# A change to a kernel

A Trainium2 kernel in Tile. Each change is traced through the code before it is run; then its result is given, and at the end why.

## The inputs

From the reference program:

~~~python
kernel_name = 'mk_gnn_preln_d1_gnn_r8_07dfc9'
def setup_inputs(seed: int=0):
    np.random.seed(seed)
    _w = jnp.asarray
    def _rec_inputs():
        import jax
        import jax.numpy as jnp
        _gk = jax.random.key(seed)
        x = -8.776e-05 + 1 * jax.random.normal(jax.random.fold_in(_gk, 1), (2500, 256), jnp.float32)
        src = jax.random.randint(jax.random.fold_in(_gk, 2), (80000,), 0, 2500, jnp.int32)
        dst = jax.random.randint(jax.random.fold_in(_gk, 3), (80000,), 0, 2500, jnp.int32)
        _o = jnp.argsort(dst, stable=True)
        src = src[_o]
        dst = dst[_o]
        return (x, src, dst)
    x, src, dst = _rec_inputs()
    def _L0_gnn_setup():
        import jax, jax.numpy as jnp
        import numpy as np
        N = 2500
        E = 40000
        DIN = 256
        DOUT = 256
        L = 3
        def _edge_conv(x, src, dst, W, b):
            xi = x[dst]
            xj = x[src]
            m = jnp.concatenate([xi, xj - xi], axis=-1) @ W + b
            s = jax.ops.segment_sum(m, dst, num_segments=N)
            cnt = jax.ops.segment_sum(jnp.ones((dst.shape[0],), m.dtype), dst, num_segments=N)
            return s / jnp.maximum(cnt, 1.0)[:, None]
        key = jax.random.key(seed)
        ks = jax.random.split(key, 4 + 2 * L)
        x = jax.random.normal(ks[0], (N, DIN), dtype=jnp.float32)
        edge_index = jax.random.randint(ks[1], (2, E), 0, N, dtype=jnp.int64)
        scale = 0.05
        inp = {'x': x, 'edge_index': edge_index}
        din = DIN
        for l in range(L):
            inp[f'W{l}'] = jax.random.normal(ks[2 + l], (2 * din, DOUT), dtype=jnp.float32) * scale
            inp[f'b{l}'] = jnp.zeros((DOUT,), dtype=jnp.float32)
            din = DOUT
        cat_dim = DIN + L * DOUT
        inp['Wf'] = jax.random.normal(ks[2 + L], (cat_dim, DOUT), dtype=jnp.float32) * scale
        inp['bf'] = jnp.zeros((DOUT,), dtype=jnp.float32)
        return inp
    _L0_gnn_all = _L0_gnn_setup()
    _L0_gnn_in = {k: v for k, v in _L0_gnn_all.items() if k in ('W0', 'b0', 'W1', 'b1', 'W2', 'b2', 'Wf', 'bf')}
    del _L0_gnn_all
    return {'x': x, 'src': src, 'dst': dst, 'L0_gnn_W0': _L0_gnn_in['W0'], 'L0_gnn_b0': _L0_gnn_in['b0'], 'L0_gnn_W1': _L0_gnn_in['W1'], 'L0_gnn_b1': _L0_gnn_in['b1'], 'L0_gnn_W2': _L0_gnn_in['W2'], 'L0_gnn_b2': _L0_gnn_in['b2'], 'L0_gnn_Wf': _L0_gnn_in['Wf'], 'L0_gnn_bf': _L0_gnn_in['bf']}
~~~

## The kernel

This version passes the check below. Parts that the changes do not touch are left out, as marked.

~~~python
from contextlib import ExitStack
import concourse.bass as bass
import concourse.tile as tile
from concourse import mybir
from concourse.masks import make_identity
from concourse._compat import with_exitstack
F32 = mybir.dt.float32
I32 = mybir.dt.int32
AF = mybir.ActivationFunctionType
OP = mybir.AluOpType
PSUM = bass.MemoryType.PSUM
DRAM = bass.MemoryType.DRAM
@with_exitstack
def general(ctx: ExitStack, tc: tile.TileContext, x, src, dst, Ws, bs, Wf, bf, out):
    nc = tc.nc
    P = 128
    N, D = x.shape
    E = src.shape[0]
    NT = (N + P - 1) // P
    NP = NT * P
    LAST = N - (NT - 1) * P
    L = len(Ws)
    DC = D // P
    NCH = E // P
    J = 5
    NB = NCH // J
    EB = J * P
    G = 512
    NG = NP // G
    TG = G // P
    KL = 5
    CELLS = NP * NP
    BIG = 4096.0
    assert E == NCH * P and NCH == NB * J and NP % G == 0 and NT % KL == 0 and EB < BIG
    assert CELLS + EB < 2 ** 24
    const = ctx.enter_context(tc.tile_pool(name="const", bufs=1))
    dram = ctx.enter_context(tc.tile_pool(name="dram", bufs=1, space=DRAM))
    ps_big = ctx.enter_context(tc.tile_pool(name="ps_big", bufs=2, space=PSUM))
    ps_one = ctx.enter_context(tc.tile_pool(name="ps_one", bufs=1, space=PSUM))
    ps_mix = ctx.enter_context(tc.tile_pool(name="ps_mix", bufs=2, space=PSUM))
    work = ctx.enter_context(tc.tile_pool(name="work", bufs=2))
    at = dram.tile([CELLS + EB, 1], F32, name="at")
    build = ctx.enter_context(ExitStack())
    bpool = build.enter_context(tc.tile_pool(name="build", bufs=1))
    bwork = build.enter_context(tc.tile_pool(name="bwork", bufs=3))
    src_i = bpool.tile([P, NCH], I32, name="src_i")
    dst_i = bpool.tile([P, NCH], I32, name="dst_i")
    nc.sync.dma_start(src_i, src.rearrange("(p c) -> p c", p=P))
    nc.scalar.dma_start(dst_i, dst.rearrange("(p c) -> p c", p=P))
    ZW = 5120
    zeros = bpool.tile([P, ZW], F32, name="zeros")
# ... lines 52 to 56 left out
    ident = const.tile([P, P], F32, name="ident")
    make_identity(nc, ident)
    ones = const.tile([P, 1], F32, name="ones")
    nc.vector.memset(ones, 1.0)
    acc = const.tile([P, NT, D], F32, name="acc")
# ... lines 62 to 67 left out
    def row_of(v, name):
        t = const.tile([P, D], F32, name=name)
        nc.scalar.dma_start(t, bass.AP(tensor=v.tensor, offset=v.offset, ap=[[0, P], [1, D]]))
        return t
    wf_sb = const.tile([P, (L + 1) * DC, D], F32, name="wf_sb")
# ... lines 73 to 75 left out
    for l in range(L):
        w = const.tile([P, 2 * DC, D], F32, name=f"w{l}")
# ... lines 78 to 80 left out
    order = bpool.tile([P, EB], I32, name="order")
    nc.gpsimd.iota(order, pattern=[[1, EB]], base=0, channel_multiplier=-1)
    spare_i = bpool.tile([P, J], I32, name="spare_i")
    nc.gpsimd.iota(spare_i, pattern=[[P, J]], base=CELLS, channel_multiplier=1)
    spare = bpool.tile([P, J], F32, name="spare")
    nc.vector.tensor_copy(spare, spare_i)
    weight = bpool.tile([P, J, EB], F32, name="weight")
# ... lines 88 to 90 left out
    key = bpool.tile([P, NCH], F32, name="key")
    nc.vector.scalar_tensor_tensor(key, src_i, float(NP), dst_i, op0=OP.mult, op1=OP.add)
    past = bpool.tile([P, NB, J], F32, name="past")
# ... lines 94 to 97 left out
    def behind(d):
        for o in latest:
            tc.add_manual_dep(d.ins, o.ins.name,
                              mybir.DependencyInfo(mybir.DependencyClass.Sync, mybir.DependencyReason.DATA),
                              reason="the same cells")
    def count_block(b):
        row = ps_big.tile([P, 2, G], F32, name="big").rearrange("p a n -> p (a n)")
# ... lines 105 to 107 left out
        found = bwork.tile([P, J], F32, name="found")
        for j in range(J):
            c = b * J + j
            junk = bwork.tile([P, EB], F32, name="junk", bufs=1)
            nc.vector.scalar_tensor_tensor(junk, row[:, :EB], key[:, c:c + 1], weight[:, j, :],
                                           op0=OP.is_equal, op1=OP.mult, accum_out=found[:, j:j + 1])
        cell = bwork.tile([P, J], F32, name="cell")
        nc.vector.scalar_tensor_tensor(cell, found, BIG, past[:, b, :], op0=OP.is_lt, op1=OP.mult)
        cell_i = bwork.tile([P, J], I32, name="cell_i")
# ... lines 117 to 127 left out
    h = [const.tile([P, NT, D], F32, name=f"h{i}") for i in range(2)]
    hT = const.tile([P, DC, NP], F32, name="hT")
    def take(l, t):
        ht = h[l % 2][:, t, :]
        pt = ps_one.tile([P, DC, P], F32, name="pt")
# ... lines 133 to 135 left out
        pf = ps_one.tile([P, D], F32, name="pf")
# ... lines 137 to 143 left out
    def normalize(t):
        stats = work.tile([P, 6], F32, name="stats")
        nc.vector.bn_stats(stats, acc[:, t, :])
        mv = work.tile([P, 2], F32, name="mv")
        nc.vector.bn_aggr(mv, stats)
        rs = work.tile([P, 1], F32, name="rs")
# ... lines 150 to 152 left out
        n = work.tile([P, D], F32, name="n")
# ... lines 154 to 156 left out
    wd = [const.tile([P, DC, D], F32, name=f"wd{l}") for l in range(L)]
# ... lines 158 to 167 left out
    stream = ctx.enter_context(tc.tile_pool(name="stream", bufs=4))
    some = const.tile([P, NT], F32, name="some")
    share = const.tile([P, NT], F32, name="share")
    def group(l, g):
        hl, hn = h[l % 2], h[(l + 1) % 2]
        pa = ps_big.tile([P, 2, G], F32, name="big")
        if l == 0:
            total = work.tile([P, G], F32, name="total")
        for q in range(0, NT, KL):
            a = stream.tile([P, KL, G], F32, name="a")
# ... lines 178 to 187 left out
        agg = work.tile([P, DC, G], F32, name="agg")
        nc.vector.tensor_copy(agg[:, 0, :], pa[:, 0, :])
        nc.scalar.copy(agg[:, 1, :], pa[:, 1, :])
        if l == 0:
            pc = ps_one.tile([P, D], F32, name="pf")
# ... lines 193 to 198 left out
        for s in range(TG):
            t = g * TG + s
            pm = ps_mix.tile([P, 2, D], F32, name="pm")
# ... lines 202 to 207 left out
            m = work.tile([P, D], F32, name="m")
# ... lines 209 to 218 left out
    def __init__(self, tc, engine):
        self.tc, self.engine = tc, engine
    def __getattr__(self, name):
        call = getattr(self.engine, name)
        def ordered(*args, **kwargs):
            return self.tc.keep_in_program_order(call(*args, **kwargs))
        return ordered
DONE = object()
def run(it):
    for _ in it:
        pass
def weave(one, n_one, two, n_two):
    i = j = 0
    while one is not None or two is not None:
        if two is None or (one is not None and i * n_two <= j * n_one):
            if next(one, DONE) is DONE:
                one = None
            i += 1
        else:
            if next(two, DONE) is DONE:
                two = None
            j += 1
def chain(*its):
    for it in its:
        yield from it
@with_exitstack
def by_windows(ctx: ExitStack, tc: tile.TileContext, x, src, dst, Ws, bs, Wf, bf, out, missing):
    nc = tc.nc
    PE, DVE, ACT, POOL, SP = nc.tensor, nc.vector, nc.scalar, nc.gpsimd, nc.sync
    PEo, DVEo, POOLo, ACTo, SPo = (InOrder(tc, e) for e in (PE, DVE, POOL, ACT, SP))
    P = 128
    N, D = x.shape
    E = src.shape[0]
    NT = (N + P - 1) // P
    NP = NT * P
    LAST = N - (NT - 1) * P
    L = len(Ws)
    DC = D // P
    R = E // P
    W = 6
    CH = 2
    S = 8
    CAP = CH * P
    SKIP = 2
    FEW = 112
    EDGES = 56
    SUMS = 8
    PAIRS = 4
    NW = (N - FEW) // W
    NV = NW * W
    WG = (NW + P - 1) // P
    IN_LAST = NW - (WG - 1) * P
    NONE = NP - 1
    NB = NT * W
    N1 = NT * (W - SKIP)
    BW = 4
    TURN = 3
    REP = 2
    AHEAD = 4
    GWS = []
    while sum(GWS) < NW:
        GWS.append(min(80, NW - sum(GWS)))
    G = max(GWS) * W
    GS = 480
    NG = len(GWS)
    Q = NT // 2
    BY_TURNS = [k for b in range(0, NT, 5) for i in (0, 1) for k in range(b + i, b + 5, 2)]
    assert NT == 2 * Q
    PAD = 96
    assert W <= S - 2 and NT * S <= 256
    MORE = 4 - R % 4
    HR = (R + MORE) // 2
# ... lines 291 to 293 left out
    const = ctx.enter_context(tc.tile_pool(name="const", bufs=1))
    dram = ctx.enter_context(tc.tile_pool(name="wdram", bufs=1, space=DRAM))
    wpool = ctx.enter_context(tc.tile_pool(name="wpool", bufs=2))
    first_layer = ctx.enter_context(ExitStack())
    early = first_layer.enter_context(tc.tile_pool(name="early", bufs=1))
    hot = first_layer.enter_context(tc.tile_pool(name="hot", bufs=2))
    head = [ctx.enter_context(ExitStack()) for _ in range(2)]
    ps_z = head[0].enter_context(tc.tile_pool(name="ps_z", bufs=4, space=PSUM, side="right"))
    ps_t = head[1].enter_context(tc.tile_pool(name="ps_t", bufs=2, space=PSUM))
    ps = [head[1].enter_context(tc.tile_pool(name="ps_c", bufs=2, space=PSUM))]
    def bank():
        return ps[-1].tile([P, 512], F32, name="bank")
    acc = const.tile([P, NT, D], F32, name="acc")
    hT = const.tile([P, DC, NP], F32, name="hT")
    zh = const.tile([P, 2, Q * D + 32], F32R, name="zh")
    zl = const.tile([P, 2, Q * D + 32], F32R, name="zl")
    key_m = early.tile([P, NW, CH, REP], BF16, name="key_m")
    key_n = early.tile([P, NW, CH, REP], BF16, name="key_n")
    away = early.tile([P, WG, CAP], BF16, name="away")
    cnt = early.tile([P, NP], BF16, name="cnt")
    share = const.tile([P, NT], F32, name="share")
    brow = const.tile([P, 2, D], F32, name="brow")
    bf_sb = const.tile([P, D], F32, name="bf_sb")
    ones = const.tile([P, 1], F32, name="ones")
    ones_b = const.tile([1, 1], BF16, name="ones_b")
    ident_b = const.tile([P, P], BF16, name="ident_b")
    iota_m = const.tile([P, P], BF16, name="iota_m")
    iota_n = const.tile([P, NB], BF16, name="iota_n")
    deg = const.tile([P, WG, W], F32, name="deg")
    gsum = const.tile([P, WG, W + 2], F32, name="gsum")
    nc_ = const.tile([P, W + 2], F32, name="nc_")
    deg_b = const.tile([P, WG, W], BF16, name="deg_b")
    lim = const.tile([P, WG], F32, name="lim")
    below = const.tile([P, WG], F32, name="below")
    const.tile([P, 16], F32, name="between")
    z_dram = [dram.tile([NP, D], F32, name=f"z_dram{l}") for l in range(L)]
    who = const.tile([P, EDGES], I32, name="who")
    sums = const.tile([P, SUMS, D], F32, name="sums")
    only = const.tile([P, FEW], F32, name="only")
    cnt_few = const.tile([P, FEW], F32R, name="cnt_few")
    mine = const.tile([P, W], F32, name="mine")
    most = const.tile([P, 1], F32, name="most")
# ... lines 336 to 338 left out
    a_dram = [dram.tile([P, NT, GS], BF16, name=f"a_dram{g}") for g in range(NG)]
    apools = [first_layer.enter_context(tc.tile_pool(name="apool0", bufs=1))]
    pre = ctx.enter_context(ExitStack())
    pp = pre.enter_context(tc.tile_pool(name="pre", bufs=1))
    pw = pre.enter_context(tc.tile_pool(name="prework", bufs=2))
    shift = pp.tile([P, P + 1], F32, name="shift")
    ident = shift[:, :P]
    def tile_of(z, t):
        return z[:, t % 2, t // 2 * D:(t // 2 + 1) * D]
    def pair_of(z, q):
        return z[:, :, q * D:(q + 1) * D]
    dst_rows = dst.rearrange("(p c) -> p c", p=P)
    dst_i = pp.tile([P, R], I32, name="dst_i")
# ... lines 352 to 354 left out
    def load_x(queue, a, b):
        queue.dma_start(acc[:, a:min(b, NT - 1), :], xr[:, a:min(b, NT - 1), :])
        if b == NT:
            queue.dma_start(acc[:LAST, NT - 1, :], x[(NT - 1) * P:N, :])
# ... lines 359 to 362 left out
    ws = [None] * L
    wfs = [None] * (L + 1)
    def load_wb(l, queue=SP):
        ws[l] = wpool.tile([P, DC, D], F32, name="wt"), wpool.tile([P, DC, D], F32, name="wb", bufs=1)
        queue.dma_start(ws[l][1], Ws[l][D:2 * D, :].rearrange("(c p) d -> p c d", p=P))
    def load_wt(l, queue=SP):
        queue.dma_start(ws[l][0], Ws[l][0:D, :].rearrange("(c p) d -> p c d", p=P))
    def load_wf(l, queue=SP):
        wfs[l] = wpool.tile([P, DC, D], F32, name="wf", bufs=1)
        queue.dma_start(wfs[l], Wf[l * D:(l + 1) * D, :].rearrange("(c p) d -> p c d", p=P))
# ... lines 373 to 376 left out
    lim_i = pp.tile([P, WG], I32, name="lim_i")
# ... lines 378 to 380 left out
    limr_i = pp.tile([P, WG * P], I32, name="limr_i")
    POOLo.iota(limr_i[:, :NW], pattern=[[W, NW]], base=FEW, channel_multiplier=0)
    POOLo.iota(limr_i[:, NW:], pattern=[[1, WG * P - NW]], base=0, channel_multiplier=0)
    row_i = pp.tile([P, MORE], I32, name="row_i")
    POOLo.iota(row_i, pattern=[[0, MORE]], base=-P, channel_multiplier=1)
    make_identity(nc, ident)
    im_i = pp.tile([P, NT * S], I32, name="im_i")
# ... lines 388 to 390 left out
    nc_i = pp.tile([P, W + 2], I32, name="nc_i")
    POOL.iota(nc_i, pattern=[[-1, W + 2]], base=0, channel_multiplier=0)
    def load_b(l, queue=SP):
        queue.dma_start(brow[PAD:PAD + 1, l % 2, :], bs[l].rearrange("(o d) -> o d", o=1))
# ... lines 395 to 408 left out
    warm = pp.tile([P, 1], F32, name="warm")
    ACTo.activation(warm, ones, AF.Sqrt)
    idle = pp.tile([P, 512], BF16, name="idle")
    DVE.memset(idle, 0.0)
    cold = [0]
    def keep_warm(n):
        cold[0] = n
    def warmed(to):
        for _ in range(cold[0]):
            PEo.matmul(to, idle[:, :P], idle, start=True, stop=True)
        cold[0] = 0
        return to
    limr = pp.tile([P, WG * P], F32, name="limr")
    first = pp.tile([P, 1], F32, name="first")
    after = pp.tile([P, 1], F32, name="after")
    behind = pp.tile([P, WG * P], F32, name="behind")
    pick = pp.tile([P, WG * P], F32R, name="pick")
    dst_r = pp.tile([P, R + MORE], F32R, name="dst_r")
    base = pp.tile([P, 2, WG], F32, name="base")
    unlim = pp.tile([P, WG], F32, name="unlim")
    start_f = pp.tile([P, WG], F32, name="start_f")
    start_i = pp.tile([P, WG], I32, name="start_i")
# ... lines 431 to 433 left out
    longer = [dram.tile([E + CAP, 1], I32, name=f"longer{i}") for i in range(2)]
    rest = pp.tile([1, 2, CAP], I32, name="rest")
    def lengthen():
        for i, of in enumerate((src, dst)):
            DVEo.memset(rest[:, i, :], -i)
            SPo.dma_start(longer[i][0:E, :].rearrange("(p c) o -> p (c o)", p=16),
                          of.rearrange("(p c) -> p c", p=16))
            SPo.dma_start(longer[i][E:, :].rearrange("(p c) o -> p (c o)", p=1), rest[:, i, :])
    def small_numbers():
        DVEo.tensor_copy(iota_m, im_i[:, :P])
        DVEo.tensor_copy(iota_n.rearrange("p (c t) -> p t c", c=W), im_i.rearrange("p (t c) -> p t c", c=S)[:, :, 1:W + 1])
        DVEo.tensor_copy(nc_, nc_i)
    def limits():
        DVEo.tensor_copy(lim, lim_i)
        DVEo.tensor_copy(limr, limr_i)
        DVEo.tensor_scalar(below, lim, -1.0, None, op0=OP.add)
        DVEo.tensor_scalar(unlim, lim, -1.0, 0.5, op0=OP.mult, op1=OP.add)
        DVEo.tensor_scalar(after, row_i[:, 0:1], -1.0, float(2 ** 20), op0=OP.is_ge, op1=OP.mult)
        DVEo.tensor_copy(dst_r[:, :MORE], row_i)
    def find_first():
        DVEo.tensor_copy(first, dst_i[:, 0:1])
        DVEo.memset(first[0:1], -1.0)
    ahead = []
    def find_next():
        ahead.append(warmed(bank()))
        PEo.matmul(ahead[0][:, 0:1], shift[:, 1:], first, start=True, stop=True)
    def find_rows():
        DVEo.tensor_add(after, ahead[0][:, 0:1], after)
        DVEo.tensor_scalar(behind, limr, after, None, op0=OP.is_gt)
        DVEo.scalar_tensor_tensor(pick, limr, first, behind, op0=OP.is_gt, op1=OP.subtract)
    row = pp.tile([P, WG], F32, name="row")
    picked = {}
    def pick_half(i, o):
        pr = picked[i, o] = warmed(bank())
        PEo.matmul(pr[:, :HR], pick[:, i * P:(i + 1) * P], dst_r[:, o * HR:(o + 1) * HR], start=True, stop=True)
    def count_half(i, o):
        pr = picked.pop((i, o))
        junk = pp.tile([P, HR], BF16, name="junk1")
        ACTo.activation(junk, pr[:, :HR], AF.Sign, bias=unlim[:, i:i + 1], accum_out=base[:, o, i:i + 1])
        if o == 0:
            ACTo.copy(row[:, i:i + 1], pr[:, 0:1])
    def search(i, j):
        sl = slice(i, j)
        DVEo.tensor_add(base[:, 0, sl], base[:, 0, sl], base[:, 1, sl])
        DVEo.tensor_scalar(start_f[:, sl], row[:, sl], float(R), float(HR + P * R - MORE), op0=OP.mult, op1=OP.add)
        DVEo.scalar_tensor_tensor(start_f[:, sl], base[:, 0, sl], -0.5, start_f[:, sl], op0=OP.mult, op1=OP.add)
        n = min(j, WG - 1)
        DVEo.tensor_scalar(start_i[:, i:n], start_f[:, i:n], 0.0, float(E - CAP), op0=OP.max, op1=OP.min)
        if j == WG:
            DVEo.tensor_scalar(start_i[:, n:], start_f[:, n:], 0.0, float(E), op0=OP.max, op1=OP.min)
    def get_edges(i):
        es = pp.tile([P, CAP], I32, name=f"es{i}")
        ed = pp.tile([P, CAP], I32, name=f"ed{i}")
        for t, of in ((ed, dst_e), (es, src_e)) if i < WG - 1 else ((ed, longer[1]), (es, longer[0])):
            POOLo.indirect_dma_start(
                out=t, out_offset=None, in_=of,
                in_offset=bass.IndirectOffsetOnAxis(ap=start_i[:, i:i + 1], axis=0))
        edges[i] = es, ed
    parts = {}
    def key_parts(i):
        es, ed = edges[i]
        lo_i = pw.tile([P, CAP], I32, name="lo_i")
        DVEo.tensor_scalar(lo_i, es, P - 1, None, op0=OP.bitwise_and)
        DVEo.tensor_scalar(away[:, i, :], ed, below[:, i:i + 1], 0.0, op0=OP.subtract, op1=OP.max)
        DVEo.scalar_tensor_tensor(away[:, i, P:], away[:, i, P:], float(SKIP + 1), away[:, i, P:],
                                  op0=OP.is_ge, op1=OP.mult)
        parts[i] = [lo_i]
    def few_edges():
        es, ed = edges[WG - 1]
        own = pp.tile([P, EDGES], I32, name="own")
        POOLo.tensor_scalar(who, es[:, :EDGES], -NONE, None, op0=OP.add)
        POOLo.tensor_scalar(own, away[:, WG - 1, :EDGES], 1.0, None, op0=OP.is_equal)
        POOLo.tensor_tensor(who, who, own, op=OP.mult)
        POOLo.tensor_scalar(who, who, NONE, None, op0=OP.add)
    def key_low(i):
        km = pw.tile([P, CAP], F32, name="km")
        ACTo.copy(km, parts[i][0])
        parts[i][0] = km
    def key_high(i):
        es = edges[i][0]
        hi_i = es if i < WG - 1 else pp.tile([P, CAP], I32, name="hi_i")
        DVEo.tensor_scalar(hi_i, es, ~(P - 1), 4, op0=OP.bitwise_and, op1=OP.logical_shift_right)
        kn = pw.tile([P, CAP], F32, name="kn")
        DVEo.scalar_tensor_tensor(kn, away[:, i, :], float(W + 1), hi_i, op0=OP.min, op1=OP.add)
        parts[i].append(kn)
    def key_turn(i):
        pt = bank()
        for q, k in enumerate(parts[i]):
            for j in range(CH):
                PEo.transpose(pt[:, q * CAP + j * P:q * CAP + (j + 1) * P], k[:, j * P:(j + 1) * P], ident)
        parts[i] = pt
    def key_copy(i, q):
        n = min(P, NW - i * P)
        to = (key_m, key_n)[q]
        ACTo.copy(to[:, i * P:i * P + n, :, :].rearrange("p n j r -> p j n r"),
                  parts[i][:, q * CAP:(q + 1) * CAP].rearrange("p (j n) -> p j n", j=CH)[:, :, :n]
                  .unsqueeze(3).to_broadcast([P, CH, n, REP]))
    def degrees(i):
        for q in range(W + 2):
            junk = hot.tile([P, CAP], BF16, name="junk2")
# ... lines 534 to 558 left out
    def shares():
# ... lines 560 to 562 left out
        found = hot.tile([P, 1], F32, name="found")
        last = deg[:, WG - 1, :]
        DVEo.scalar_tensor_tensor(last, last, most, mine, op0=OP.min, op1=OP.mult)
# ... lines 566 to 570 left out
        some = hot.tile([P, NT], F32, name="some")
# ... lines 572 to 576 left out
    mv = pp.tile([P, NT, 2], F32, name="mv")
    rs = pp.tile([P, NT], F32, name="rs")
    off = pp.tile([P, NT], F32, name="off")
    def stats(q):
        t0, t1 = 2 * q, 2 * q + 2
        sts = {}
        for t in range(t0, t1 + 1):
            if t < t1:
                sts[t] = pw.tile([P, 6], F32, name="st", bufs=3)
                DVEo.bn_stats(sts[t], acc[:, t, :])
            if t > t0:
                DVEo.bn_aggr(mv[:, t - 1, :], sts[t - 1])
    def spread(q, p):
        DVEo.tensor_scalar(rs[:, 2 * q:2 * p], mv[:, 2 * q:2 * p, 1], 1e-5, None, op0=OP.add)
    def roots(q, p):
        ACTo.activation(rs[:, 2 * q:2 * p], rs[:, 2 * q:2 * p], AF.Sqrt)
    def scales(q, p):
        t0, t1 = 2 * q, 2 * p
        DVEo.reciprocal(rs[:, t0:t1], rs[:, t0:t1])
        DVEo.scalar_tensor_tensor(off[:, t0:t1], mv[:, t0:t1, 0], -1.0, rs[:, t0:t1], op0=OP.mult, op1=OP.mult)
    def normalize(q):
        for t in (2 * q, 2 * q + 1):
            h = acc[:, t, :]
            if q >= 2:
                POOLo.tensor_scalar(h, h, rs[:, t:t + 1], off[:, t:t + 1], op0=OP.mult, op1=OP.add)
            else:
                ACTo.activation(h, h, AF.Identity, bias=off[:, t:t + 1], scale=rs[:, t:t + 1])
    turned, pz = {}, {}
    def turn(q):
        pt = turned[q] = warmed(ps_t.tile([P, 512], F32, name="turned"))
        for i in range(2):
            for c in range(DC):
                PEo.transpose(pt[:, i * D + c * P:i * D + (c + 1) * P], acc[:, 2 * q + i, c * P:(c + 1) * P], ident)
    def take_turned(q):
        ACTo.activation(hT[:, :, 2 * q * P:(2 * q + 2) * P].rearrange("p c (i n) -> p i c n", i=2),
                        turned.pop(q).rearrange("p (i c n) -> p i c n", i=2, c=DC), AF.Relu)
    def product(q, w):
        to = pz[q, w is wfs[0]] = warmed(ps_z.tile([P, DC * D], F32, name="pz"))
        for i in range(2):
            t = 2 * q + i
            for c in range(DC):
                PEo.matmul(to[:, i * D:(i + 1) * D], hT[:, c, t * P:(t + 1) * P], w[:, c, :],
                           start=(c == 0), stop=(c == DC - 1))
    zf0 = pp.tile([P, D], F32, name="zf0")
    def with_b():
        DVEo.tensor_add(zf0, pz[Q - 1, False][:, D:], brow[:, 0, :])
    def split_high(q):
        t, p = 2 * q, pz[q, False]
        if q == Q - 1:
            ACTo.copy(tile_of(zh, t), p[:, :D])
            ACTo.copy(tile_of(zh, t + 1), zf0)
        else:
            ACTo.copy(pair_of(zh, q), p.rearrange("p (i d) -> p i d", i=2))
    def split_low(q):
        t, p = 2 * q, pz.pop((q, False))
        if q == Q - 1:
            DVEo.tensor_sub(tile_of(zl, t), p[:, :D], tile_of(zh, t).bitcast(F32))
            DVEo.tensor_sub(tile_of(zl, t + 1), zf0, tile_of(zh, t + 1).bitcast(F32))
        else:
            DVEo.tensor_sub(pair_of(zl, q), p.rearrange("p (i d) -> p i d", i=2), pair_of(zh, q).bitcast(F32))
    def first_final(q):
        ACTo.copy(acc[:, 2 * q:2 * q + 2, :], pz.pop((q, True)).rearrange("p (i d) -> p i d", i=2))
    def add_rest(a, b):
        DVEo.tensor_add(acc[:, a:b, :], acc[:, a:b, :], bf_sb.unsqueeze(1).to_broadcast([P, b - a, D]))
        full = min(b, NT - 1)
        POOLo.dma_start(acc[:, a:full, :], xr[:, a:full, :], accum_op=OP.add)
        if b == NT:
            POOLo.dma_start(acc[:LAST, NT - 1, :], x[(NT - 1) * P:N, :], accum_op=OP.add)
    def final(l, *ts):
        po = bank()
        for i, t in enumerate(ts):
            for c in range(DC):
                PEo.matmul(po[:, i * D:(i + 1) * D], hT[:, c, t * P:(t + 1) * P], wfs[l][:, c, :],
                           start=(c == 0), stop=(c == DC - 1))
        for i, t in enumerate(ts):
            DVEo.scalar_tensor_tensor(acc[:, t, :], po[:, i * D:(i + 1) * D], share[:, t:t + 1], acc[:, t, :],
                                      op0=OP.mult, op1=OP.add)
            if l == L:
                n = P if t < NT - 1 else LAST
                SPo.dma_start(out[t * P:t * P + n, :], acc[:n, t, :])
    def group_of(g):
        return FEW + sum(GWS[:g]) * W, GWS[g] * W
    def touched(g):
        c0, n = group_of(g)
        return [t for t in range(NT) if (t + 1) * P > c0 and t * P < c0 + n]
    def new_a(g):
        return apools[g % 2].tile([P, NT, GS], F32R, name="a")
    windows = [(g, s, min(BW, GWS[g] - s)) for g in range(NG) for s in range(0, GWS[g], BW)]
    ones_of = {}
    def compare(b):
# ... lines 667 to 670 left out
        one_m = hot.tile([P, BW * CH, P], BF16, name="one_m", bufs=AHEAD)
        one_n = hot.tile([P, BW, NB + N1], BF16, name="one_n", bufs=AHEAD)
# ... lines 673 to 682 left out
    def counts(b):
        _, s, nb = windows[b]
        one_m, one_n = ones_of.pop(b)
        pb = counted[b] = bank()
        for w in range(nb):
            PEo.matmul(pb[:, w * NB:(w + 1) * NB], one_m[:, w * CH, :], one_n[:, w, :NB], start=True, stop=False)
            PEo.matmul(pb[:, (w + 1) * NB - N1:(w + 1) * NB], one_m[:, w * CH + 1, :], one_n[:, w, NB:],
                       start=False, stop=True)
    def take_counts(b, a):
        _, s, nb = windows[b]
        ACTo.copy(
            a[:, :, s * W:(s + nb) * W].rearrange("p t (w c) -> p t w c", c=W),
            counted.pop(b)[:, :nb * NB].rearrange("p (w c t) -> p t w c", w=nb, c=W))
    def build(g, a):
        bs = [b for b in range(len(windows)) if windows[b][0] == g]
        for i in range(0, len(bs), TURN):
            for b in bs[i:i + TURN]:
                counts(b)
            for b in bs[i:i + TURN]:
                take_counts(b, a)
            for b in bs[i:i + TURN]:
                compare(b + AHEAD)
            yield
    def finish(g, a):
        c0, n = group_of(g)
        if n < GS:
            DVEo.memset(a[:, :, n:].bitcast(F32), 0.0)
        ACTo.copy(a[PAD:PAD + 1, NT - 1, :n], cnt[PAD:PAD + 1, c0:c0 + n])
        gathered(GATHERED[g])
        store_a(g, a)
        yield
    def store_a(g, a):
        if g < alone:
            for t in range(0, NT, 5):
                POOLo.dma_start(a_dram[g][:, t:t + 5, :], a[:, t:t + 5, :].bitcast(F32))
            return
        short = new_a(g + 1).rearrange("p t n -> p (t n)").bitcast(BF16)[:, :NT * GS].rearrange(
            "p (t n) -> p t n", n=GS)
        for t in range(0, NT, 2):
            ACTo.copy(short[:, t:t + 2, :], a[:, t:t + 2, :].bitcast(F32))
        for t in range(0, NT, Q):
            SPo.dma_start(a_dram[g][:, t:t + Q, :], short[:, t:t + Q, :])
    def by_count(g):
        c0, n = group_of(g) if g < NG else (0, FEW)
        for o in range(DC):
            DVEo.tensor_mul(hT[:, o, c0:c0 + n], hT[:, o, c0:c0 + n], cnt[:, c0:c0 + n])
    def keep_nodes(l, a, b):
        to = z_dram[l][a * P:b * P, :].rearrange("(q i p) d -> p i q d", i=2, p=P)
        ways = [(slice(0, 2), 0)] if b - a == 2 else [(i, slice(None)) for i in range(2)]
        def tiles_of(z):
            return z[:, :, a // 2 * D:b // 2 * D].bitcast(F32).rearrange("p i (q d) -> p i q d", d=D)
        for i, q in ways:
            SPo.dma_start(to[:, i, q, :], tiles_of(zh)[:, i, q, :])
        yield
        for i, q in ways:
            POOLo.dma_start(to[:, i, q, :], tiles_of(zl)[:, i, q, :], accum_op=OP.add)
    def gather(l):
        for e in range(EDGES):
            POOLo.indirect_dma_start(
                out=sums[:, e % SUMS, :], out_offset=None, in_=z_dram[l][:, :],
                in_offset=bass.IndirectOffsetOnAxis(ap=who[:, e:e + 1], axis=0),
                **({"compute_op": OP.add} if e >= SUMS else {}))
            yield
    first_gather = [None, 0]
    def gathered(n):
        if first_gather[0] is None:
            first_gather[0] = gather(0)
        while first_gather[1] < n:
            next(first_gather[0], None)
            first_gather[1] += 1
    few_banks = []
    def few_start(l):
        few_banks[:] = bank(), bank()
        for o, pa in enumerate(few_banks):
            for c in range(DC):
                PEo.matmul(pa[:, :FEW], ws[l][0][:, c, o * P:(o + 1) * P], hT[:, c, :FEW], start=(c == 0), stop=False)
            for z in (zh, zl):
                PEo.matmul(pa[:, :FEW], tile_of(z, NT - 1)[:, o * P:(o + 1) * P], cnt_few, start=False, stop=False)
    def few_end():
        n = SUMS
        while n > 1:
            n //= 2
            DVEo.tensor_add(sums[:, :n, :], sums[:, :n, :], sums[:, n:2 * n, :])
        for o, pa in enumerate(few_banks):
            PEo.matmul(pa[:, :FEW], sums[:, 0, o * P:(o + 1) * P], only, start=False, stop=True)
            ACTo.activation(hT[:, o, :FEW], pa[:, :FEW], AF.Relu)
    unit = [None]
    def layer(l, g, a, own, PE=PE, ACT=ACT):
        c0, n = group_of(g)
        pa = ps_agg.tile([P, DC, 512], F32, name="pa")
# ... lines 773 to 777 left out
        for kind, i in units:
            last.update({o: (kind, i, o) for o in (range(DC) if kind == 0 else ways[i][:1])})
        for kind, i in units:
            if kind == 0:
                for o in range(DC):
                    for z in (zh, zl):
                        unit[0] = PE.matmul(pa[:, o, :n], tile_of(z, i)[:, o * P:(o + 1) * P], a[:, i, :n],
                                            start=(i == 0 and z is zh),
                                            stop=(z is zl and last[o] == (kind, i, o)))
            else:
                o, c = ways[i]
                unit[0] = PE.matmul(pa[:, o, :n], ws[l][0][:, c, o * P:(o + 1) * P], hT[:, c, c0:c0 + n],
                                    start=False, stop=(last[o] == (kind, i, o)))
            yield
        ACT.activation(hT[:, :, c0:c0 + n], pa[:, :, :n], AF.Relu)
# ... lines 793 to 795 left out
    acts = {
        "lim": limits, "first": find_first, "next": find_next, "pick": find_rows,
        "long": lengthen,
        "dstr": lambda: ACTo.copy(dst_r[:, MORE:], dst_i),
        "pk": lambda i: pick_half(i // 10, i % 10), "sg": lambda i: count_half(i // 10, i % 10),
        "se": lambda i: search(*((0, 1), (1, WG))[i]), "ge": get_edges,
        "ix": few_edges, "ka": key_parts, "km": key_low, "kb": key_high, "kt": key_turn,
        "k1": lambda i: key_copy(i, 0), "k2": lambda i: key_copy(i, 1),
        "io": small_numbers, "ws": lambda: DVEo.tensor_sub(ws[0][0], ws[0][0], ws[0][1]),
        "st": stats, "rs": lambda g: spread(*groups[g]), "sq": lambda g: roots(*groups[g]),
        "sc": lambda g: scales(*groups[g]), "N": normalize, "T": turn, "R": take_turned,
        "Z": lambda q: product(q, ws[0][1]), "V": lambda q: with_b(), "H": split_high, "L": split_low,
        "F": lambda q: product(q, wfs[0]), "G": first_final,
        "X": lambda i: next(kept[i]), "Y": lambda i: next(kept[i], None),
        "B": compare, "C": counts, "E": lambda b: take_counts(b, a),
        "warm": keep_warm,
    }
    order = """
# ... lines 814 to 820 left out
        F9 B11 B12 C11 G8 E10 C12 R4 E12 E11 B13 F5 B14 C13 R3 B15 C14 E13 E14 L8 Y2 B16 Z3 G9 B17 C15 C16 H3 X3 E15
        G5 B18 F3 C17 E16 C18 F4 E17 B19 C19 Z4 L3 Y3 G3 B20 E18 B21 F2 E19 B22 H4 X4 L4 Y4 G4 B23 G2 ws
    """
    def perform(order):
        for name in order.split():
            act = name if name in acts else name[:2] if name[:2] in ("k1", "k2") else name.rstrip("0123456789")
            acts[act](*([int(name[len(act):])] if name != act else []))
    perform(order)
    head[1].close()
    banks0 = ctx.enter_context(ExitStack())
    ps_agg = banks0.enter_context(tc.tile_pool(name="ps_agg", bufs=2, space=PSUM))
    head[0].close()
    ps.append(banks0.enter_context(tc.tile_pool(name="ps", bufs=4, space=PSUM)))
    pre.close()
    apools.append(first_layer.enter_context(tc.tile_pool(name="apool1", bufs=1)))
    def later_loads():
        load_wb(1, SPo)
        load_wt(1, SPo)
        load_wf(1, SPo)
        SPo.dma_start(bf_sb, bass.AP(tensor=bf.tensor, offset=bf.offset, ap=[[0, P], [1, D]]))
        yield
    LATE = [NT] * 4
    GATHERED = [0, 8, 21, 34, EDGES]
    extra = chain(degrees(0), finish(0, a), later_loads(), degrees(1))
    for g in range(NG):
        at = {}
        own = LATE
        if g + 1 < NG:
# ... lines 849 to 853 left out
            if g:
                own = [u + 1 - i for i, u in enumerate(sorted(at)[1:5])]
        else:
            extra = shares()
        for u, _ in enumerate(layer(0, g, a, own, PEo, ACTo)):
            if u in at:
                next(one)
            next(extra, None)
            if g == 0 and u % 2:
                next(extra, None)
            if g == 0 and u == NT // 2 + 3:
                by_count(0)
            if u == NT - 1 and g + 1 < NG:
# ... lines 867 to 877 left out
    ps.append(ctx.enter_context(tc.tile_pool(name="ps8", bufs=8, space=PSUM)))
    tmps = ctx.enter_context(tc.tile_pool(name="tmps", bufs=5))
    stage = ctx.enter_context(tc.tile_pool(name="stage", bufs=3))
    ready = ctx.enter_context(tc.tile_pool(name="ready", bufs=7))
    late = ctx.enter_context(tc.tile_pool(name="late", bufs=1))
    sh = late.tile([P, 2, Q * D + 32], F32R, name="sh")
    sl = late.tile([P, 2, Q * D + 32], F32R, name="sl")
    wsum = late.tile([P, 4, P], F32, name="wsum")
    S3, S5, S2, S4 = range(4)
    SEVEN = (("x", 0, 0), "b11"), (("x", 0, 1), "b21"), (("s", S4), "b22"), (("s", S5), "r1"), \
        (("s", S2), "r2"), (("s", S3), "r3"), (("x", 1, 1), "r4")
    CHUNKS = [(1, 2), (3, 4), (5, 6), (7, 8), (9, 0)]
    LEAD = 5
    def tmp():
        return tmps.tile([P, 512], F32, name="tmp")
    def combine(to, x):
        DVEo.tensor_sub(to[:, S3:S5 + 1, :], x[:, 0::3, :], x[:, 1:2, :].to_broadcast([P, 2, P]))
        DVEo.scalar_tensor_tensor(to[:, S2, :], to[:, S5, :], -1.0, x[:, 0, :], op0=OP.mult, op1=OP.subtract)
        DVEo.scalar_tensor_tensor(to[:, S4, :], x[:, 2, :], -1.0, to[:, S2, :], op0=OP.mult, op1=OP.subtract)
    def both_of(z, t):
        return z[:, t % 2, :Q * D].rearrange("p (i q d) -> p i q d", i=2, d=D)[:, :, t // 2, :]
    def sums_of(z, t):
        return z[:, t % 2, t // 2 * 2 * D:(t // 2 + 1) * 2 * D]
    def nodes_pair(l, t):
        two = t, t + Q
        pz = bank()
        for i, u in enumerate(two):
            for c in range(DC):
                PEo.matmul(pz[:, i * D:(i + 1) * D], hT[:, c, u * P:(u + 1) * P], ws[l][1][:, c, :],
                           start=(c == 0), stop=(c == DC - 1))
        zf = tmp()
        for i, u in enumerate(two):
            part = slice(i * D, (i + 1) * D)
            if u == NT - 1:
                DVEo.scalar_tensor_tensor(zf[:, part], pz[:, part], share[:, u:u + 1], brow[:, l % 2, :],
                                          op0=OP.mult, op1=OP.add)
            else:
                ACTo.activation(zf[:, part], pz[:, part], AF.Copy, scale=share[:, u:u + 1])
        SPo.dma_start(z_dram[l].rearrange("(h t p) d -> p h t d", h=2, p=P)[:, :, t, :],
                      zf.rearrange("p (h d) -> p h d", h=2))
        ACTo.copy(both_of(zh, t), zf.rearrange("p (h d) -> p h d", h=2))
        raw = tmp()
        combine(raw.rearrange("p (s n) -> p s n", s=4), zf.rearrange("p (s n) -> p s n", s=4))
        ACTo.copy(sums_of(sh, t), raw)
        DVEo.tensor_sub(both_of(zl, t), zf.rearrange("p (h d) -> p h d", h=2), both_of(zh, t).bitcast(F32))
        final(l, *two)
        DVEo.tensor_sub(sums_of(sl, t), raw, sums_of(sh, t).bitcast(F32))
    def part_of(what, z, j):
        if what[0] == "x":
            return tile_of((zh, zl)[z], j + what[2] * Q)[:, what[1] * P:(what[1] + 1) * P]
        return sums_of((sh, sl)[z], j)[:, what[1] * P:(what[1] + 1) * P]
    class Pair:
        def __init__(self, l, i):
            self.l, self.i = l, i
            self.one, self.two = (slice(c0, c0 + n) for c0, n in map(group_of, pairs[i]))
            self.bank = {}
        def load(self, c):
            st = stage.tile([P, 4, 2, GS], BF16, name="staged")
            j0, j1 = CHUNKS[c]
            for k, n in ((0, 2),) if j1 == j0 + 1 else ((0, 1), (1, 1)):
                j = CHUNKS[c][k]
                for i, g in enumerate(pairs[self.i]):
                    SPo.dma_start(st[:, 2 * i:2 * i + 2, k:k + n, :],
                                  a_dram[g].rearrange("p (h j) n -> p h j n", h=2)[:, :, j:j + n, :])
            return st
        def make(self, c, what, st, made):
            to = made[what] = ready.tile([P, 2, GS], F32R, name="block")
            b11, b21, b12, b22 = (st[:, i, :, :] for i in range(4))
            if what[0] == "b":
                ACTo.copy(to, {"b11": b11, "b21": b21, "b22": b22}[what])
            elif what == "r1":
                DVEo.tensor_add(to, b11, b12)
            elif what == "r2":
                DVEo.tensor_add(to, made["r1"].bitcast(F32), b22)
            elif what == "r3":
                DVEo.tensor_sub(to, made["r2"].bitcast(F32), b11)
            else:
                DVEo.tensor_add(to, made["r2"].bitcast(F32), b21)
        def own_sums(self):
            one, two = self.one, self.two
            r = self.r = {k: tmp()[:, :GS] for k in ("r1", "r2", "r3", "r4")}
            DVEo.tensor_add(r["r1"], hT[:, 0, one], hT[:, 0, two])
            DVEo.tensor_add(r["r2"], r["r1"], hT[:, 1, two])
            DVEo.tensor_sub(r["r3"], r["r2"], hT[:, 0, one])
            DVEo.tensor_add(r["r4"], r["r2"], hT[:, 1, one])
        def multiply(self, c, part, what, made):
            if c == 0:
                self.bank[what] = bank()[:, :GS]
            to = self.bank[what]
            if c == len(CHUNKS) - 1:
                if part[0] == "x":
                    w = ws[self.l][0][:, part[2], part[1] * P:(part[1] + 1) * P]
                else:
                    w = wsum[:, part[1], :]
                m = {"b11": hT[:, 0, self.one], "b21": hT[:, 1, self.one], "b22": hT[:, 1, self.two]}.get(what)
                PEo.matmul(to, w, self.r[what] if m is None else m, start=False, stop=False)
            for k, j in enumerate(CHUNKS[c]):
                for z in range(2):
                    unit[0] = PEo.matmul(to, part_of(part, z, j), made[what][:, k, :],
                                         start=(c == 0 and k == 0 and z == 0),
                                         stop=(c == len(CHUNKS) - 1 and k == 1 and z == 1))
        def take(self, what):
            m, one, two = self.bank.pop(what), self.one, self.two
# ... lines 981 to 996 left out
            elif what == "r3":
                DVEo.tensor_add(self.v, m, self.v)
                DVEo.tensor_add(hT[:, 1, two], self.v, self.e5)
                ACTo.activation(hT[:, :, two], hT[:, :, two], AF.Relu, scale=-1.0)
            else:
                DVEo.tensor_add(hT[:, 1, one], m, self.v)
                ACTo.activation(hT[:, :, one], hT[:, :, one], AF.Relu)
    class Alone:
        def __init__(self, l):
            self.l = l
            self.c0, self.n = group_of(alone)
        def load(self, c):
            st = stage.tile([P, 4, 2, GS], BF16, name="staged").rearrange("p a b n -> p (a b) n")[:, :4, :]
            SPo.dma_start(st, a_dram[alone][:, 4 * c:4 * c + 4, :])
            return st
        def make(self, c, i, st, made):
            made[i] = ready.tile([P, 2, GS], F32R, name="block")
            ACTo.copy(made[i], st[:, 2 * i:2 * i + 2, :])
        def multiply(self, c, i, made):
            n = self.n
            if c == 0 and i == 0:
                self.banks = [bank(), bank()]
            for k in range(2):
                t = 4 * c + 2 * i + k
                for o in range(DC):
                    for z in (zh, zl):
                        unit[0] = PEo.matmul(self.banks[o][:, :n], tile_of(z, t)[:, o * P:(o + 1) * P],
                                             made[i][:, k, :n], start=(t == 0 and z is zh), stop=False)
            if c == 4 and i == 1:
                for o in range(DC):
                    for cc in range(DC):
                        PEo.matmul(self.banks[o][:, :n], ws[self.l][0][:, cc, o * P:(o + 1) * P],
                                   hT[:, cc, self.c0:self.c0 + n], start=False, stop=(cc == DC - 1))
                for o in range(DC):
                    ACTo.activation(hT[:, o, self.c0:self.c0 + n], self.banks[o][:, :n], AF.Relu)
    def steps_of(l):
        steps, loads = [], []
        for p in Pair(l, 0), Alone(l), Pair(l, 1):
            for c in range(5):
                loads.append((p, c))
                made = {}
                for part, what in SEVEN if isinstance(p, Pair) else ((None, 0), (None, 1)):
                    steps.append((len(loads) - 1, p, c, part, what, made))
        return steps, loads
    class Stream:
        def __init__(self, l):
            self.l = l
            self.steps, self.loads = steps_of(l)
            self.loaded, self.n = [], 0
        def load(self, upto):
            while len(self.loaded) < min(upto, len(self.loads)):
                p, c = self.loads[len(self.loaded)]
                self.loaded.append(p.load(c))
        def make(self, upto):
            while self.n < min(upto, len(self.steps)):
                m, p, c, part, what, made = self.steps[self.n]
                p.make(c, what, self.loaded[m], made)
                self.n += 1
                if self.n == len(self.steps) or self.steps[self.n][0] != m:
                    self.load(m + 4)
        def run(self, tick, between):
            for n, (m, p, c, part, what, made) in enumerate(self.steps):
                for then in between.get(n, ()):
                    then()
                self.make(n + LEAD + 1)
                if isinstance(p, Pair):
                    if c == 2 and what == "b11":
                        p.own_sums()
                    p.multiply(c, part, what, made)
                    if c == len(CHUNKS) - 1:
                        p.take(what)
                else:
                    p.multiply(c, what, made)
                tick(n, p)
    DVEo.tensor_sub(ws[1][0], ws[1][0], ws[1][1])
    for l in range(1, L):
        stream = Stream(l)
        stream.load(3)
        few_start(l - 1)
        order = [1, 2, 3, 4, 5, 6, 7, 8, 9] if l == 1 else [6, 7, 1, 2, 3, 4, 5, 8, 9]
        for i, t in enumerate(order):
            nodes_pair(l, t)
            if i == 7:
                combine(wsum, ws[l][0].rearrange("p c (o n) -> p (c o) n", o=2))
                stream.make(LEAD)
        few = gather(l)
        def first_nodes():
            nodes_pair(l, 0)
            for _ in range(EDGES // 2):
                next(few)
            load_wf(l + 1, SPo)
            if l + 1 < L:
                load_b(l + 1, SPo)
                load_wb(l + 1, SPo)
                load_wt(l + 1, SPo)
        rest = [0]
        def tick(n, p):
            if isinstance(p, Alone) and rest[0] < NT:
                if l == 1:
                    add_rest(rest[0], rest[0] + 5)
                rest[0] += 5
                for _ in range(EDGES // 8):
                    next(few)
        stream.run(tick, {4: [few_end], 7: [first_nodes]})
        if l + 1 < L:
            DVEo.tensor_sub(ws[l + 1][0], ws[l + 1][0], ws[l + 1][1])
    ts = [*range(1, 8), NT - 3, NT - 2, NT - 1, *range(8, NT - 3)]
    few_start(L - 1)
    for i, t in enumerate(ts):
        if i == 8:
            few_end()
        if i == 14:
            final(L, 0)
        final(L, t)
def gnn_kernel(tc: tile.TileContext, x, src, dst, Ws, bs, Wf, bf, out):
    nc = tc.nc
    with tc.tile_pool(name="flag", bufs=1) as flag:
        missing = flag.tile([1, 1], I32, name="missing")
        by_windows(tc, x, src, dst, Ws, bs, Wf, bf, out, missing)
        again = nc.values_load(missing, min_val=0, max_val=1)
        with tc.If(again > 0):
            general(tc, x, src, dst, Ws, bs, Wf, bf, out)
_LAYERS = 3
_INS = ["x", "src", "dst"] + [f"L0_gnn_{n}{l}" for l in range(_LAYERS) for n in "Wb"] + ["L0_gnn_Wf", "L0_gnn_bf"]
def kernel(**inputs):
# ... lines 1122 to 1125 left out
    from concourse.bass_utils import run_bass_kernel_spmd as _run
    nc = _bacc.Bacc("TRN2", target_bir_lowering=False, num_devices=1)
    arrays, aps = {}, {}
    for name in _INS:
        a = _np.ascontiguousarray(inputs[name])
        arrays[f"in_{name}_dram"] = a
        aps[name] = nc.dram_tensor(f"in_{name}_dram", a.shape, _mybir.dt.from_np(a.dtype), kind="ExternalInput").ap()
    shape = tuple(inputs["x"].shape)
    out = nc.dram_tensor("out_0_dram", shape, _mybir.dt.float32, kind="ExternalOutput").ap()
# ... lines 1135 to 1141 left out
~~~

## The check

Each version is built for the chip and then run in the instruction-level simulator with its race detector on. The run must end, and the outputs must be finite and agree with the reference within bounds. A version can fail by a data race, a semaphore race, a deadlock, NaN or inf, wrong values, a read of memory that it has not written, or a refusal by the build. The simulator fills memory that was never written with NaN and refuses most reads of bytes that still belong to an earlier tile. Tile gives a tile its slot at its first write; tiles of one tag take their slots in the order in which the code first writes them, while other ready work may be reordered; a deadlock over slots is found when the kernel is built.

## Change 1, to the kernel above

~~~diff
--- before.py
+++ after.py
@@ -758,11 +758,12 @@
                 PEo.matmul(pa[:, :FEW], ws[l][0][:, c, o * P:(o + 1) * P], hT[:, c, :FEW], start=(c == 0), stop=False)
             for z in (zh, zl):
                 PEo.matmul(pa[:, :FEW], tile_of(z, NT - 1)[:, o * P:(o + 1) * P], cnt_few, start=False, stop=False)
-    def few_end():
+    def add_sums():
         n = SUMS
         while n > 1:
             n //= 2
-            DVEo.tensor_add(sums[:, :n, :], sums[:, :n, :], sums[:, n:2 * n, :])
+            POOLo.tensor_add(sums[:, :n, :], sums[:, :n, :], sums[:, n:2 * n, :])
+    def few_end():
         for o, pa in enumerate(few_banks):
             PEo.matmul(pa[:, :FEW], sums[:, 0, o * P:(o + 1) * P], only, start=False, stop=True)
             ACTo.activation(hT[:, o, :FEW], pa[:, :FEW], AF.Relu)
@@ -1072,13 +1073,13 @@
     for l in range(1, L):
         stream = Stream(l)
         stream.load(3)
+        add_sums()
         few_start(l - 1)
         order = [1, 2, 3, 4, 5, 6, 7, 8, 9] if l == 1 else [6, 7, 1, 2, 3, 4, 5, 8, 9]
         for i, t in enumerate(order):
             nodes_pair(l, t)
             if i == 7:
-                combine(wsum, ws[l][0].rearrange("p c (o n) -> p (c o) n", o=2))
-                stream.make(LEAD)
+                stream.make(3)
         few = gather(l)
         def first_nodes():
             nodes_pair(l, 0)
@@ -1097,13 +1098,15 @@
                 rest[0] += 5
                 for _ in range(EDGES // 8):
                     next(few)
-        stream.run(tick, {4: [few_end], 7: [first_nodes]})
+        stream.run(tick, {7: [few_end], 12: [first_nodes], 14: [
+            lambda: combine(wsum, ws[l][0].rearrange("p c (o n) -> p (c o) n", o=2))]})
         if l + 1 < L:
             DVEo.tensor_sub(ws[l + 1][0], ws[l + 1][0], ws[l + 1][1])
     ts = [*range(1, 8), NT - 3, NT - 2, NT - 1, *range(8, NT - 3)]
+    add_sums()
     few_start(L - 1)
     for i, t in enumerate(ts):
-        if i == 8:
+        if i == 10:
             few_end()
         if i == 14:
             final(L, 0)
~~~

### Trace

1. The diff, hunk by hunk.
 - `few_end` is split. The halving loop over `sums` becomes `add_sums` and moves from `DVEo` to `POOLo`; `few_end` keeps two closing matmuls into `few_banks` and two Relu writes to `hT[:, o, :FEW]`.
 - In the `l` loop, `add_sums()` is called before `few_start(l - 1)`. `combine(wsum, ...)` leaves `i == 7`, and `stream.make(LEAD)` becomes `stream.make(3)`.
 - The `between` map changes from `{4: few_end, 7: first_nodes}` to `{7: few_end, 12: first_nodes, 14: combine}`. PSUM tag `bank`, `hT`, `sums`, `wsum` and `z_dram` are touched.
 - At the tail, `add_sums()` precedes `few_start(L - 1)`, and `few_end` moves from `i == 8` to `i == 10`.

2. `add_sums` on the Pool engine: is the operand legal? `sums` is `const.tile([P, SUMS, D], F32)`, which is SBUF. The Trainium skill (GPSIMD Engine Reference) bars that engine only from PSUM and allows elementwise adds. Trips have n = 4, 2, 1: slots 0..3 += 4..7, 0..1 += 2..3, 0 += 1. Output and first input coincide element for element, and each core stays on its own 16 partitions, so the cross-core warning on that page is not met. Legal.

3. Are all gathers traced before the adds read? For l = 1, `gathered(GATHERED[g])` runs in `finish`. NW = (2500 - 112) // 6 = 398, so GWS = 80, 80, 80, 80, 78 and NG = 5; `GATHERED[4]` is EDGES = 56. For later passes, `first_nodes` advances 28, and `tick` during `Alone` advances 7 on four occasions (rest = 0, 5, 10, 15), again 28. Total 56, before the next `add_sums`. The accesses to `sums` are tracked tile accesses, so the adds wait for the DMAs. This closes.

4. Could the next gather overwrite `sums[:, 0]` before the closing matmul reads it? `few_end` sits at step 7 and `first_nodes`, which starts `gather(l)`, at step 12. The overwrite is later in code and becomes a tracked write after read. Closed.

5. `combine` at step 14: who reads `wsum`? Only `multiply` with `c == len(CHUNKS) - 1`, which is c = 4. `steps_of` gives Pair 0 seven steps per chunk: c = 0 is steps 0..6, c = 2 is 14..20, c = 4 is 28..34. Step 14 precedes 28. Its input `ws[l][0]` is still alive, because `load_wt(l + 1)` takes the other of two `wt` slots, and that slot's last reader is `few_start(l - 1)`. Closed.

6. `stream.make(3)`: `run` begins with `self.make(n + LEAD + 1)`, which at n = 0 makes six blocks, so the smaller first call only shifts blocks later. `ready` has 7 slots. No missing write.

7. `first_nodes` at 12: `nodes_pair(l, 0)` writes node tiles 0 and 10. Their first use is chunk `(9, 0)`, c = 4, steps 28 on. Its read of `hT` columns 0..127 comes after `few_end` at 7 and before `take` at 28. Data order holds.

8. PSUM slots of tag `bank`: how many are live before `few_end`? The pool is `tile_pool(name="ps8", bufs=8, space=PSUM)`, appended to `ps` before the loop, and `bank()` takes `[P, 512]` F32, 2 KiB, one bank each. `few_start` writes `few_banks[:] = bank(), bank()`: 2 slots. These stay occupied until `few_end`, which still writes and reads them: `PEo.matmul(pa[:, :FEW], sums[:, 0, ...], only, start=False, stop=True)` and the Relu.

9. The nine `nodes_pair` calls take a `pz` and a `po` each. Both are read out within the call and freed, so the other 6 slots circulate. At the start of `stream.run`, 2 are held by the few group.

10. Steps by hand, after the change. `multiply` does `if c == 0: self.bank[what] = bank()[:, :GS]`, and the slot is released only after `take`, called when `c == len(CHUNKS) - 1`, step 28 at the earliest.
 - n = 0 (`b11`): 3 held.
 - n = 3 (`r1`): 6 held.
 - n = 5 (`r3`): 8 held, pool full.
 - n = 6 (`r4`): a ninth is requested by its first matmul.
 - n = 7: `between.get(7)` yields `few_end`, whose matmuls would free two.

11. Before the change: `few_end` ran ahead of n = 4 with 2 + 4 = 6 held. After it, n = 4..6 brought the Pair to 7, leaving 1 for `first_nodes`, whose `pz` and `po` use it in turn. The count agrees with the pool of 8 there.

12. Can `few_end` run ahead of the `r4` matmul? Both go through `PEo`, an `InOrder` wrapper whose `ordered` returns `self.tc.keep_in_program_order(call(...))`. The `r4` matmul is written at step 6 and the few matmuls after it, so on the TensorE they stay behind. The `r4` matmul waits for a slot. The few slots need the later matmuls, and the six Pair slots need `take` at steps 28..34, which follows still more in-order matmuls. A cycle of waits. The head of `class InOrder` is left out, but the printed body shows the ordering call.

13. Could an earlier `bank` tile free a slot instead? All `nodes_pair` banks are already released by their own readers; the eight holders are exactly the two few banks and `b11, b21, b22, r1, r2, r3`. None is releasable without a later PE instruction. The failure occurs already at l = 1, on any schedule that honours program order.

14. Tail loop: `few_start` holds 2, each `final(L, t)` uses one transient bank, and `few_end` at i = 10 precedes `final(L, 0)` at i = 14, the only reader of columns 0..111. Closed.

15. Weighing: data order, engine legality and the lifetime of `sums`, `wsum` and `hT` all hold. The certain fault is the demand for nine simultaneous `bank` tiles with eight slots, where the release is ordered after the ninth's first write. The forecast is a slot deadlock, found when the kernel is built.

Verdict before the run: it deadlocks (chance of passing: 4 in 100).

### Result

The version deadlocked.

~~~text
DeadlockException: Deadlock detected!
Tile bank_3358 (needed by I-3359, InstMatmult from kernel.py::224) is waiting for a slot of tag 'bank' (without tag= or offset=, a tile's tag is its name) of pool 'ps8' (bufs=8); all of that tag's slots are held by bank_3075, bank_3076, bank_3313, bank_3323, bank_3330, bank_3337, bank_3344, bank_3351.
Tile staged_3375 (needed by I-3376, InstDMACopy from kernel.py::224) is waiting for a slot of tag 'staged' (without tag= or offset=, a tile's tag is its name) of pool 'stage' (bufs=3); all of that tag's slots are held by staged_3066, staged_3069, staged_3320.
Tile block_3373 (needed by I-3374, InstTensorTensor from kernel.py::224) is waiting for a slot of tag 'block' (without tag= or offset=, a tile's tag is its name) of pool 'ready' (bufs=7); all of that tag's slots are held by block_3318, block_3328, block_3335, block_3342, block_3349, block_3356, block_3367.
If the tiles on a line above must be live at the same time, raise bufs= for their tag or give some of them another tag.
  line 1138, in kernel: with _tile.TileContext(nc) as tc:
~~~

## Trying a fix

Steps 10 and 12 found it: `bank_3358`, refused in `ps8` (`bufs=8`), is the ninth tile, `r4` at n = 6; `bank_3075` and `bank_3076` are the few pair, the other six Pair 0's. The repair must write `few_end` ahead of that matmul; key 6 is the latest place.

~~~diff
--- before.py
+++ after.py
@@ -1099,5 +1099,5 @@
                 for _ in range(EDGES // 8):
                     next(few)
-        stream.run(tick, {7: [few_end], 12: [first_nodes], 14: [
+        stream.run(tick, {6: [few_end], 12: [first_nodes], 14: [
             lambda: combine(wsum, ws[l][0].rearrange("p c (o n) -> p (c o) n", o=2))]})
         if l + 1 < L:
~~~

`between.get(6)` runs before the multiply of step 6, so eight banks are held when `few_end` releases two, and `r4` makes seven. `first_nodes` at 12 keeps one slot for `pz`, then `po`. The `staged` and `block` waits should clear, since their releases follow the stalled matmuls. The risk is a fault hidden behind the deadlock, in the Pool adds or the later `first_nodes`; traced orders hold, so a pass is likely. Chance of passing: 84 in 100.

The patched version passed the check.

The run confirms that with `few_end` at step 6 the eight slots suffice, and that the `staged` and `block` waits clear; it was not a run on a chip. The "must" before the run is too strict: any other release of a few bank that can run before the `r4` matmul would also give it a slot. The patch cures the fault and gives up one of the three steps by which the change delayed `few_end`. The Pool adds, `first_nodes` at 12, `combine` at 14 and the tail passed together; no run tested any of them alone.

## Why change 1 failed

When an in-order TensorE write needs a `bank()` slot and the pool is full, at least one held tile must be released by work that can run before that write. A pool that is full only until earlier work reads a tile out makes the write wait and does no harm. The rule comes from `bufs=8` on `ps8` and from the program order of `PEo`. Before the change, `few_end` at step 4 closed the few group with two slots still free, so the Pair never asked for a ninth slot.

On a chip. The build stops while the instructions are being ordered, so no program exists and nothing reaches a chip.

The trace in hindsight. The forecast was right. Steps 8, 10 and 12 decided it and hold, but for the end of one range in step 12: the six held Pair tiles are taken at steps 28 to 33, and step 34 takes `r4`. Step 14 is false in "the only reader of columns 0..111": `few_start(L - 1)` also reads `hT[:, c, :FEW]`, but it is written before `few_end`, so nothing fails there. Step 3 rests partly on left-out lines, since the `finish` calls beyond `finish(0, a)` are not printed. Step 12 noted the missing class head; the result supports the order it took from the printed body. Step 5 is inexact in "Only `multiply`": `combine` itself reads the `S5` and `S2` parts of `wsum` that it has just written, which changes nothing for later readers. Step 6 is inexact in "makes six blocks": after `stream.make(3)` the call at n = 0 makes three more, which brings the count to six. The deadlock did not test the closings in steps 2 to 5 and 7; the patched version ran to the end and passed with the same adds, gathers and `combine`, which bears them out for the check.

To carry over. When a change moves the code that closes an open PSUM group, count the tiles of its tag still held at every first write before the new place, and check whether an in-order engine keeps the closing matmuls behind the one that lacks a slot.
